# A change to a kernel

A Trainium2 kernel in raw Bass for eight cores. Each change is traced through the code before it is run; then its result is given, and at the end why.

## The inputs

From the reference program:

~~~python
kernel_name = 'mk_seq_preln_d1_jaxref_2048_32a997'
def setup_inputs(seed: int = 0):
    np.random.seed(seed)
    _w = jnp.asarray
    def _L0_attn_setup():
        import jax, jax.numpy as jnp
        import numpy as np
        D_MODEL = 2048
        D_INNER = 4096
        LN_EPS = 1e-05
        key = jax.random.key(seed)
        k1, k2, k3, k4 = jax.random.split(key, 4)
        B, S = (2, 4096)
        x = jax.random.normal(k1, (B, S, D_MODEL), dtype=jnp.float32)
        gamma = jnp.ones((D_MODEL,), dtype=jnp.float32)
        beta = jnp.zeros((D_MODEL,), dtype=jnp.float32)
        W_in = jax.random.normal(k2, (2 * D_INNER, D_MODEL), dtype=jnp.float32) * 0.02
        W_out = jax.random.normal(k3, (D_MODEL, D_INNER), dtype=jnp.float32) * 0.02
        dt_min, dt_max = (0.001, 0.1)
        dt = jax.random.uniform(k4, (D_INNER,), dtype=jnp.float32) * (dt_max - dt_min) + dt_min
        return {'x': x, 'gamma': gamma, 'beta': beta, 'W_in': W_in, 'W_out': W_out, 'dt': dt}
    _L0_attn_in = _L0_attn_setup()
    def _L0_ffn_setup():
        import jax, jax.numpy as jnp
        import numpy as np
        DIM = 2048
        HID = 5632
        ZERO_POINT = 128.0
        def _qlinear(x, wq, scale):
            W = (wq.astype(jnp.float32) - ZERO_POINT) * scale[:, None]
            return jnp.einsum('bsd,hd->bsh', x, W)
        key = jax.random.key(seed)
        ks = jax.random.split(key, 7)
        B, S = (4, 2048)
        sg = jax.random.uniform(ks[1], (HID,)) * (0.02 / np.sqrt(DIM)) + 0.0001
        su = jax.random.uniform(ks[3], (HID,)) * (0.02 / np.sqrt(DIM)) + 0.0001
        sd = jax.random.uniform(ks[5], (DIM,)) * (0.02 / np.sqrt(HID)) + 0.0001
        return {'x': jax.random.normal(ks[0], (B, S, DIM), dtype=jnp.float32), 'wq_gate': jax.random.randint(ks[2], (HID, DIM), 0, 256, dtype=jnp.int32), 's_gate': sg, 'wq_up': jax.random.randint(ks[4], (HID, DIM), 0, 256, dtype=jnp.int32), 's_up': su, 'wq_down': jax.random.randint(ks[6], (DIM, HID), 0, 256, dtype=jnp.int32), 's_down': sd}
    _L0_ffn_in = _L0_ffn_setup()
    _d = {
        "L0_attn_x": _L0_attn_in["x"],
        "L0_attn_gamma": _L0_attn_in["gamma"],
        "L0_attn_beta": _L0_attn_in["beta"],
        "L0_attn_W_in": _L0_attn_in["W_in"],
        "L0_attn_W_out": _L0_attn_in["W_out"],
        "L0_attn_dt": _L0_attn_in["dt"],
        "L0_ffn_wq_gate": _L0_ffn_in["wq_gate"],
        "L0_ffn_s_gate": _L0_ffn_in["s_gate"],
        "L0_ffn_wq_up": _L0_ffn_in["wq_up"],
        "L0_ffn_s_up": _L0_ffn_in["s_up"],
        "L0_ffn_wq_down": _L0_ffn_in["wq_down"],
        "L0_ffn_s_down": _L0_ffn_in["s_down"],
    }
    _x0 = _d["L0_attn_x"]
    _d["L0_attn_x"] = jax.random.normal(jax.random.fold_in(jax.random.key(seed), 1), (4, 8192, 2048), dtype=_x0.dtype)
    del _x0
    return _d
~~~

## The kernel

This version passes the check below. Parts that the changes do not touch are left out, as marked.

~~~python
import math
import numpy as np
import concourse.bass as bass
import concourse.mybir as mybir
from concourse.bass_utils import run_bass_kernel_spmd
from concourse.alu_op_type import AluOpType as OP
F32 = mybir.dt.float32
BF16 = mybir.dt.bfloat16
I32 = mybir.dt.int32
AF = mybir.ActivationFunctionType
AX = mybir.AxisListType.X
NCORES = 8
TPC = 4096
T = 1024
HT = 512
NS = TPC // T
D = 2048
ND = 16
NZ = 32
H = 5632
NH = 44
EPS = 1e-5
NWB = 7
NXS = 5
# ... lines 25 to 28 left out
MMT = 0.2155
MAGIC = 0x5F3759DF
class Plan:
# ... lines 32 to 34 left out
    def op(self, eng, key, fn, waits=(), lab=None, sem=None):
        self.n += 1
        self.q[eng].append((key, self.n, fn, tuple(waits), lab, sem))
    def settle(self):
        self.at, cnt = {}, {}
        for eng, ops in self.q.items():
            ops.sort(key=lambda o: (o[0], o[1]))
            for key, n, fn, waits, lab, sem in ops:
                if sem is None and (eng != "pe" or lab is not None):
                    sem_, step = eng, 1
                elif sem is not None:
                    sem_, step = sem, 16
# ... lines 47 to 49 left out
                if lab is not None:
                    assert lab not in self.at, lab
                    self.at[lab] = (sem_, cnt[sem_], key, n)
        self.total = cnt
        for eng, ops in self.q.items():
            for key, n, fn, waits, lab, sem in ops:
                for w in waits:
                    assert self.at[w][2:] < (key, n), (eng, lab, w, key, self.at[w])
    def emit(self, eng, E, sems):
        seen, own = {}, 0
        for key, n, fn, waits, lab, sem in self.q[eng]:
# ... lines 61 to 65 left out
            compute = sem is None and eng in ("dve", "act", "pool")
# ... lines 67 to 70 left out
            if sem is not None:
                ins.then_inc(sems[sem], 16)
            elif eng != "pe" or lab is not None:
                ins.then_inc(sems[eng], 1)
                own += 1
def build_program():
    nc = bass.Bass("TRN2", target_bir_lowering=False, dynamic_dma_scratch_size=4096)
    x_in = nc.dram_tensor("x", [NS, ND, 128, T], F32, kind="ExternalInput")
    xr_in = nc.dram_tensor("xr", [NS, 8, 128, D], F32, kind="ExternalInput")
    idm_in = nc.dram_tensor("idm", [128, 128], F32, kind="ExternalInput")
    out_hbm = nc.dram_tensor("out", [NS, ND, 128, T], F32, kind="ExternalOutput")
    winT = nc.dram_tensor("winT", [2 * NZ, 128, D], F32, kind="ExternalInput")
    woutT = nc.dram_tensor("woutT", [2 * ND, 128, D], F32, kind="ExternalInput")
    wqg = nc.dram_tensor("wqg", [NH, 128, D], I32, kind="ExternalInput")
    wqu = nc.dram_tensor("wqu", [NH, 128, D], I32, kind="ExternalInput")
    wqd = nc.dram_tensor("wqd", [4 * ND, 128, 11 * 128], I32, kind="ExternalInput")
    sg_in = nc.dram_tensor("sgc", [128, NH], F32, kind="ExternalInput")
    su_in = nc.dram_tensor("suc", [128, NH], F32, kind="ExternalInput")
    sd_in = nc.dram_tensor("sdc", [128, ND], F32, kind="ExternalInput")
    gc_in = nc.dram_tensor("gcc", [128, ND], F32, kind="ExternalInput")
    bc_in = nc.dram_tensor("bcc", [128, ND], F32, kind="ExternalInput")
    dtc_in = nc.dram_tensor("dtc", [128, NZ], F32, kind="ExternalInput")
    win_s = nc.dram_tensor("win_s", [2 * NZ, 128, D], BF16, kind="Internal")
# ... lines 94 to 99 stand in the diff
    xc_s = nc.dram_tensor("xc_s", [NS, 8, 128, 7 * HT], BF16, kind="Internal")
    P = Plan()
    import contextlib
    with contextlib.ExitStack() as st:
        def sb(name, shape, dt):
            return st.enter_context(nc.sbuf_tensor(name, shape, dt))
        ar = sb("ar", [128, 68480], BF16)
        wb = [sb(f"wb{i}", [128, D], BF16) for i in range(NWB)]
        xs = [sb(f"xs{i}", [128, T], F32) for i in range(NXS)]
        tbb = sb("tbb", [128, 2 * T], F32)
        tb = [tbb[:, 0:T], tbb[:, T:2 * T]]
        gs = [sb(f"gs{i}", [128, T], F32) for i in range(4)]
        mu = sb("mu", [128, T], F32)
        r1 = sb("r1", [128, T], F32)
        ac = sb("ac", [128, T], F32)
        mr = gs[3]
        ones = sb("ones", [128, 128], F32)
# ... lines 117 to 119 left out
        sdt = sb("sdt", [128, ND], F32)
        gct = sb("gct", [128, ND], F32)
        bct = sb("bct", [128, ND], F32)
        dtw = sb("dtw", [128, NZ], F32)
        sm = sb("sm", [128, 4], F32)
        idf = sb("idf", [128, 128], F32)
        cols = sb("cols", [128, 76], F32)
        pp = [st.enter_context(nc.psum_tensor(f"pp{i}", [128, T], F32)) for i in range(4)]
        xnT = ar[:, 0:ND * T]
        QB, AB, OB = ND * T, 28672, 61440
        def actv(h, lo=0, hi=T):
            return ar[:, AB + h * T + lo:AB + h * T + hi]
        qi_f = [ar[:, QB + i * 4096:QB + (i + 1) * 4096].bitcast(F32) for i in range(NQI)]
        qb = [ar[:, QB + i * 2816:QB + (i + 1) * 2816].bitcast(I32) for i in range(3)]
        qa = [ar[:, QB + 8448 + i * 1408:QB + 8448 + (i + 1) * 1408] for i in range(2)]
        qo = [ar[:, OB + i * 1408:OB + (i + 1) * 1408] for i in range(5)]
        cm = [cols[:, 0:8], cols[:, 8:16]]
        cr = [cols[:, 16:24], cols[:, 24:32]]
        cv, cy, ct = cols[:, 32:40], cols[:, 40:48], cols[:, 48:56]
        vp = [cols[:, 56:64], cols[:, 64:72]]
        cp = cols[:, 72:76]
        xnat = [ar[:, AB + t * 4096:AB + (t + 1) * 4096].bitcast(F32) for t in range(8)]
        xnn = [x[:, :].bitcast(BF16) for x in (xs[0], xs[1], xs[2], xs[3], tb[0], tb[1], ac, r1)]
        idb = gs[3][:, 512:576].bitcast(BF16)
        dmb = [gs[3][:, 0:128], gs[3][:, 128:256]]
        bnb = gs[3][:, 256:280]
        mv = gs[3][:, 288:304]
        def xc(i, k):
            o = (k * 7 + i - 1) * HT
            return ar[:, o:o + HT]
        def xq(i):
            return tbb[:, (i - 1) * HT // 2:i * HT // 2].bitcast(BF16)
        def ax(i, j):
            o = AB + ((i - 1) * NJ + j) * HT
# ... lines 154 to 160 stand in the diff
                     + [f"xl{i}" for i in range(NXS)] + [f"xw{i}" for i in range(NXS)])
        sems = {n: st.enter_context(nc.semaphore("s_" + n)) for n in sem_names}
        P.op("pool", -1001, lambda E: E.dma_start(dtw[:, :], dtc_in[:, :]), lab="cdw", sem="cdw")
        consts = [(idf, idm_in), (gct, gc_in), (bct, bc_in), (sgt, sg_in), (sut, su_in), (sdt, sd_in)]
        for i, (t_, h_) in enumerate(consts):
            P.op("pool", -1000 + i, lambda E, t_=t_, h_=h_: E.dma_start(t_[:, :], h_[:, :]),
                 lab="cst" if i == len(consts) - 1 else None, sem="cst")
        P.op("dve", -1000, lambda E: E.memset(ones[:, :], 1.0 / D), lab="ones")
        P.op("dve", -999, lambda E: E.memset(m128[:, :], -128.0), lab="m128")
        P.op("act", -99, lambda E: E.activation(idb, idf[:, :], AF.Copy), ["cst"], "idb")
        dps = pp[0]
        P.op("dve", -98, lambda E: E.tensor_reduce(sm[:, 0:1], dtw[:, :], AX, OP.min), ["cdw"], "dtm0")
        P.op("pe", -97, lambda E: E.matmul(dps[0:1, 0:128], sm[:, 0:1], idf[:, :], start=True, stop=True), ["dtm0", "cst"], "dtrow")
        P.op("dve", -54.4, lambda E: E.tensor_reduce(sm[0:1, 2:3], dps[0:1, 0:128], AX, OP.min), ["dtrow"], "dtm1")
        P.op("pe", -54.3, lambda E: E.matmul(dps[:, 256:257], ones[0:1, :], sm[0:1, 2:3], start=True, stop=True), ["dtm1", "ones"], "dtall")
        P.op("dve", -53.4, lambda E: E.tensor_single_scalar(sm[:, 1:2], dps[:, 256:257], float(D), OP.mult), ["dtall"], "dtmin")
        P.op("act", -53.3, lambda E: E.activation(dtw[:, :], dtw[:, :], AF.Exp, scale=-1.0, bias=sm[:, 1:2]), ["dtmin"], "dtex")
        P.op("dve", -52.4, lambda E: E.tensor_reduce(sm[:, 2:3], dtw[:, :], AX, OP.add), ["dtex"], "dts0")
        P.op("pe", -52.3, lambda E: E.matmul(dps[:, 260:261], ones[:, :], sm[:, 2:3], start=True, stop=True), ["dts0"], "dtsum")
        P.op("dve", -20.5, lambda E: E.reciprocal(sm[:, 3:4], dps[:, 260:261]), ["dtsum"], "dtrec")
        P.op("dve", -20.4, lambda E: E.tensor_scalar(dtw[:, :], dtw[:, :], sm[:, 3:4], 1.0 / D, OP.mult, OP.mult), (), "dtw")
        clock = {"t": 0.0, "u": 0}
        free = {}
        def unit(dur):
            u = clock["u"]
            clock["u"] += 1
            t = clock["t"]
            clock["t"] = t + dur
            return u, t, t + dur
        slabs = []
        def slab_use(src, n, kept, t0, t1, last):
            slabs.append((src, n, kept, t0, t1, last))
            return len(slabs) - 1
        def mm_unit(parts, moving, mwait):
            nk = sum(p[3] for p in parts)
            u, t0, t1 = unit(2 * nk * MMT)
            ps = pp[u % 4]
            t = t0
            done = 0
            for kind, idx, k0, n in parts:
                te = t + 2 * n * MMT
                g = slab_use({"win": win_s, "wout": wout_s}[kind][idx], D, [f"st:{kind}:{idx}"], t, te, f"su{len(slabs)}")
                for j in range(n):
                    for hf in range(2):
                        k = k0 + j
                        waits = [f"sl{g}"] if j == 0 and hf == 0 else []
                        if done == 0 and hf == 0 and u >= 4:
                            waits.append(free[u - 4])
                        if hf == 0 and mwait(k) is not None:
                            waits.append(mwait(k))
                        last = j == n - 1 and hf == 1
                        P.op("pe", t + (2 * j + hf) * MMT,
                             lambda E, ps=ps, hf=hf, g=g, j=j, k=k, a=done == 0, z=done == nk - 1: E.matmul(
                                 ps[:, hf * HT:(hf + 1) * HT], wb[g % NWB][:, j * 128:(j + 1) * 128],
                                 moving(k, hf), start=a, stop=z),
                             waits, f"su{g}" if last else None)
                    done += 1
                t = te
            return u, ps, f"su{g}", t1
        phase = {"two": False}
        sets = {"v": 0}
        set_free = {}
        def take_set():
            v = sets["v"]
            sets["v"] = v + 1
            if v >= 3:
                return v, pp[v % 3], set_free[v - 3]
            return v, pp[v % 3], [free[max(u for u in free if u % 4 == v % 3)]]
        def release(u, lab):
            if phase["two"]:
# ... lines 231 to 250 stand in the diff
        def place_streams():
            jobs.sort(key=lambda j: j[:2])
            freed = []
            for i, (t, _, src, waits, use) in enumerate(jobs):
                s = i % NXS
                tl = t - 25.0
                w = list(waits)
                if i >= NXS:
                    labs, tf = freed[i - NXS]
                    w += labs if isinstance(labs, list) else [labs]
# ... lines 261 to 282 stand in the diff
                    P.op("dve", t, lambda E: E.tensor_tensor(xs[s][:, :], xs[s][:, :], mu[:, :], OP.subtract),
                         [ld, f"{tag}mu"], f"{tag}c{c}")
                    P.op("act", t + .5, lambda E: E.activation(xs[s][:, :], xs[s][:, :], AF.Square), [f"{tag}c{c}"], f"{tag}q{c}")
                    if c == 0:
                        P.op("dve", t + 3, lambda E: E.tensor_copy(ac[:, :], xs[s][:, :]), [f"{tag}q{c}"], f"{tag}v{c}")
                    else:
                        P.op("dve", t + 3, lambda E: E.tensor_tensor(ac[:, :], ac[:, :], xs[s][:, :], OP.add),
                             [f"{tag}q{c}"], f"{tag}v{c}")
                    return f"{tag}v{c}", t + 3
# ... lines 292 to 317 stand in the diff
                hold = {}
                def one(i, sl, ld, t_, k=k, hold=hold, h=0):
                    hold[h] = sl
                    c = 2 * (k % 2) + h
                    P.op("act", t_ + h * .1, lambda E: E.activation(xs[sl][:, :], xs[sl][:, :], AF.Identity, accum_out=cp[:, c:c + 1]),
                         [ld], f"ss{s}:{k}:{h}")
                    if h == 1:
                        P.op("dve", t_ + 3.0, lambda E: E.tensor_scalar(nm[:, k:k + 1], cp[:, c - 1:c], cp[:, c:c + 1], -1.0 / D,
                                                                      OP.add, OP.mult), [f"ss{s}:{k}:1"], f"nm{s}:{k}")
                        for g in range(2):
                            z = hold[g]
                            P.op("act", t_ + 6.0 + g * .1, lambda E, z=z, g=g: E.activation(
                                xs[z][:, :], xs[z][:, :], AF.Square, bias=nm[:, k:k + 1], accum_out=vp[g][:, k:k + 1]),
                                [f"nm{s}:{k}"], f"sv{s}:{k}:{g}")
                    return f"sv{s}:{k}:{h}", t_ + 6.2
                stream(t + k * dt - .001, xr_in[s, k, :, 0:T], ["T0"], one)
                stream(t + k * dt, xr_in[s, k, :, T:D], ["T0"], lambda i, sl, ld, t_, one=one: one(i, sl, ld, t_, h=1))
            t += 7 * dt + 9.0
# ... lines 336 to 359 stand in the diff
                    return f"xn{s}:{c}", t + 1
                return f
            for c in range(ND):
                stream(t + c * dt, x_in[s, c], [], use(c))
        xp = [gs[0], gs[1]]
        xp_free = [[], []]
        def ln2_apply(s, t0, dt, zdone):
            for k in range(8):
                t = t0 + k * dt
                for i in range(2):
                    sl = i
                    c = k + 8 * i
                    P.op("sp", t - .55 * dt + i * .1, lambda E, sl=sl, c=c: E.dma_start(xp[sl][:, :], x2_s[s, c]),
                         [f"x2w{s}:{c}"] + xp_free[sl], f"xp{s}:{c}", f"xp{sl}")
# ... lines 374 to 380 stand in the diff
                P.op("act", t + 2.1, lambda E, x=x22, k=k: E.activation(xc(5, k), x, AF.Copy), [f"xh{s}:{k + 8}"], f"xa{s}:{k}")
                for n, (i, p, q, op_) in enumerate([(1, x11, x22, OP.add), (3, x12, x22, OP.subtract), (4, x21, x11, OP.subtract),
                                                    (6, x11, x12, OP.add), (7, x21, x22, OP.add)]):
                    P.op("dve", t + .5 + n * .01, lambda E, i=i, p=p, q=q, op_=op_, k=k: E.tensor_tensor(xc(i, k), p, q, op_),
                         zdone, f"xv{s}:{k}" if n == 4 else None)
                for i in range(2):
                    xp_free[i] = [f"xv{s}:{k}", f"xa{s}:{k}"]
        def ln2_keep(s, t0, dt):
            for k in range(8):
                t = t0 + k * dt
                hold = {}
                def first(i, sl, ld, t_, k=k, hold=hold):
                    hold["a"] = (sl, ld)
                    return [f"xv{s}:{k}", f"xa{s}:{k}"], t_ + .5 * dt
                def second(i, sl, ld, t_, k=k, hold=hold):
                    tiles = [hold["a"], (sl, ld)]
# ... lines 397 to 403 stand in the diff
                    P.op("act", t_ + .2 * dt, lambda E: E.activation(xq(2), x11, AF.Copy), [f"xh{s}:{k}"] + kept)
                    P.op("act", t_ + .23 * dt, lambda E: E.activation(xq(5), x22, AF.Copy), [f"xh{s}:{k + 8}"], f"xa{s}:{k}")
                    for n, (i, p, q, op_) in enumerate([(1, x11, x22, OP.add), (3, x12, x22, OP.subtract), (4, x21, x11, OP.subtract),
                                                        (6, x11, x12, OP.add), (7, x21, x22, OP.add)]):
                        P.op("dve", t_ + (.2 + n * .05) * dt, lambda E, i=i, p=p, q=q, op_=op_: E.tensor_tensor(xq(i), p, q, op_),
                             kept, f"xv{s}:{k}" if n == 4 else None)
                    P.op("pool", t_ + .5 * dt, lambda E: E.dma_start(xc_s[s, k], tbb[:, 0:7 * HT // 2].bitcast(BF16)),
                         [f"xv{s}:{k}", f"xa{s}:{k}"], f"xcw{s}:{k}", f"xv{k % 2}")
                    return [f"xv{s}:{k}", f"xa{s}:{k}"], t_ + .5 * dt
                stream(t - .001, x2_s[s, k], [f"x2w{s}:{k}"], first)
                stream(t, x2_s[s, k + 8], [f"x2w{s}:{k + 8}"], second)
        def ln2_load(s, t, dt, w):
            for k in range(8):
                P.op("sp", t + k * dt, lambda E, k=k: E.dma_start(ar[:, k * 7 * HT:(k + 1) * 7 * HT], xc_s[s, k]),
                     w + [f"xcw{s}:{k}"], f"xk{s}:{k}", f"xk{k}")
        q_freed = []
        def staging(t, src):
# ... lines 421 to 428 left out
            P.op("sp", tl, lambda E: E.dma_start(qi_f[s], src), ws, f"q{i}", f"qi{s}")
            return qi_f[s], f"q{i}"
        MS = [(0, 5), (0, 2), (1, 5), (1, 2), (0, 1), (1, 1), (0, 3), (0, 4), (1, 3), (1, 4), (0, 6), (0, 7), (1, 6), (1, 7)]
        groups = [("gu", p, g) for p in range(NP2) for g in range(2)] + [("dn", q * NDP + d, 0) for q in range(2) for d in range(NDP)]
        def stored(kind, a, g, i):
            return f"st:{kind}:{a}:{g}:{i}"
        def dst_of(kind, a, g, i):
            if kind == "gu":
# ... lines 437 to 442 left out
        def convert(j, t, dt):
            kind, a, g = groups[j]
# ... lines 445 to 455 left out
            before = {0: ["c6"], 1: ["c7"], 2: ["c6"], 3: ["c2"]}
            for m, b in enumerate([0, 3, 1, 2]):
                N = 4 * j + m
                tc = t + m * .25 * dt
                lab = f"{name[b]}:{j}"
# ... lines 461 to 532 left out
        def first_half(h, by_dve, t_col, t_norm, t_tr):
            lo = 4 * h
# ... lines 535 to 549 left out
            for c in range(ND):
                ps = pp[c % 4][:, HT:T]
                w = [f"xn0:{h}:{c - 4}"] if c >= 4 else ([f"xn0:0:{12 + c}"] if h else [])
                for i in range(4):
                    P.op("pe", t_tr + c * .45 + i * .1, lambda E, ps=ps, i=i, c=c: E.matmul(
                        ps[:, i * 128:(i + 1) * 128], xnn[lo + i][:, c * 128:(c + 1) * 128], idb, start=True, stop=True),
                        w + ["idb"] + [f"nz{t}" for t in range(lo, lo + 4)] if i == 0 else [], f"tr{h}:{c}" if i == 3 else None)
                dst = xnT[:, c * T + h * HT:c * T + (h + 1) * HT]
                if c % 2:
                    P.op("dve", t_tr + c * .45 + .4, lambda E, ps=ps, dst=dst, c=c: E.tensor_scalar(
                        dst, ps, gct[:, c:c + 1], bct[:, c:c + 1], OP.mult, OP.add), [f"tr{h}:{c}", "cst"], f"xn0:{h}:{c}")
                else:
                    P.op("act", t_tr + c * .45 + .4, lambda E, ps=ps, dst=dst, c=c: E.activation(
                        dst, ps, AF.Identity, scale=gct[:, c:c + 1], bias=bct[:, c:c + 1]), [f"tr{h}:{c}", "cst"], f"xn0:{h}:{c}")
# ... lines 564 to 571 left out
        P.op("pe", -11.9, lambda E: E.matmul(pp[0][:, HT:HT + 128], idb, idb, start=True, stop=True), ["xn0:0:12"], "T0")
        first = []
        for i in range(4):
            u, _, _ = unit(0)
            d = 16 * MMT
            g = slab_use(win_s[i], D, [f"st:win:{i}"], i * d, 21.5 + (i + 1) * d, f"su{len(slabs)}")
            for hf in range(2):
                for k in range(ND):
                    t = (21.5 if hf else 0.0) + i * d + k * MMT
                    w = [f"xn0:{hf}:{k}"] if i == 0 else []
                    if (i, hf, k) == (0, 0, 0):
                        w.append("dtrec")
                    if k == 0:
                        w += [f"xn0:1:{12 + i}"] if hf else [f"sl{g}"]
                    last = k == ND - 1
                    P.op("pe", t, lambda E, u=u, g=g, hf=hf, k=k: E.matmul(
                        pp[u][:, hf * HT:(hf + 1) * HT], wb[g % NWB][:, k * 128:(k + 1) * 128], xnT[:, k * T + hf * HT:k * T + (hf + 1) * HT],
                        start=k == 0, stop=k == ND - 1), w, (f"su{g}" if hf else f"h0:{i}") if last else None)
# ... lines 590 to 623 stand in the diff
                z_last[s] = gu[2]
            to0 = clock["t"]
            if nxt:
                ln1_apply(s + 1, to0 + 9.0, 12.0, [z_last[s]])
            for d in range(ND):
                u, ps, lab, t1 = mm_unit([("wout", 2 * d, 0, 16), ("wout", 2 * d + 1, 16, 16)], a_moving,
# ... lines 630 to 637 stand in the diff
                            P.op("dve", t + 6.4, lambda E: E.tensor_copy(tb[1], xs[sl][:, :]), [f"asw{s - 1}"] if s else [f"tr1:{ND - 1}"], f"as{s}:{d}")
                        else:
                            P.op("dve", t + 6.4, lambda E: E.tensor_tensor(tb[1], tb[1], xs[sl][:, :], OP.add), (), f"as{s}:{d}")
                        P.op("pool", t + 5.7, lambda E: E.dma_start(x2_s[s, d], xs[sl][:, :]), [f"x2{s}:{d}"],
                             f"x2w{s}:{d}", f"xw{sl}")
                        if d == ND - 1:
                            P.op("pool", t + 7.0, lambda E: E.dma_start(acc_s[s], tb[1]), [f"as{s}:{d}"], f"asw{s}", "aw")
                        return [f"x2w{s}:{d}", f"as{s}:{d}"], t + 13.0
                    return f
                stream(t1 - 5.0, x_in[s, d], [], use())
                free[u] = f"x2{s}:{d}"
            s_out_last[s] = lab
            if s:
                conv_at += [(tz0 + 12.0 * (s == 1), to0, 18 if s == NS - 1 else 17)]
                if nxt:
                    conv_at += [(to0, clock["t"], 4)]
            if s == NS - 1:
# ... lines 655 to 663 left out
        phase["two"] = True
        last_gate = f"ac{NS - 1}:{NZ - 1}:1"
        RT = [gs[0][:, 0:HT], gs[0][:, HT:T], gs[1][:, 0:HT], gs[1][:, HT:T]]
        r_free = [[last_gate] for _ in range(4)]
        r_rot = [0]
        z_free = [[free[max(u for u in free if u % 4 == 3)]] for _ in range(2)]
        u11, g12, g21, g11 = gs[2][:, 0:HT], gs[2][:, HT:T], gs[3][:, 0:HT], gs[3][:, HT:T]
        def duo(tag, nk, late, moving, mwait, slab_of):
            sets_ = [take_set() for _ in range(2)]
# ... lines 673 to 685 left out
            for n in range(14):
                key, src, ncol, kept, off, opens, closes = slab_of(n, *MS[n])
# ... lines 688 to 696 left out
            for n, k0, k1 in runs:
# ... lines 698 to 701 left out
                sl, off = first[n, "g"]
                for k in range(k0, k1):
                    w = list(mwait(i, k))
# ... lines 705 to 770 left out
        def dn_duo(s, q, w):
# ... lines 772 to 775 left out
            def mwait(i, k):
                return [(f"ca{s}:" if i in (2, 5) else f"cv{s}:") + str(q * NJ + k)]
            X, Y, R, te = duo(tag, NJ, w == 0, ax, mwait, slab_of)
            dst = y_s if q == 0 else out_hbm
            for g in range(2):
                d = 2 * w + g
                r, ri = R[g]
                lo, hi = slice(0, HT), slice(HT, T)
                def rows(dd, first, early, late, g=g, r=r, d=d):
                    src = x2_s[s, dd] if q == 0 else y_s[s, dd]
                    kept = f"x2w{s}:{dd}" if q == 0 else f"yw{s}:{dd}"
                    sd = sdt[:, dd:dd + 1]
                    def use(i, sl, ld, t):
                        def add(at, half, ps, ws, lab):
                            v = xs[sl][:, half]
                            P.op("dve", at, lambda E: E.scalar_tensor_tensor(v, ps, sd, v, OP.mult, OP.add), ws, lab)
                        add(te[g, 1] + .4 + .1 * (dd >= 8), first, r, [ld, f"rr{tag}:{g}", "cst"], f"pr{tag}:{dd}")
                        (eh, eb, el, em), (lh, lb, ll, lm) = early, late
                        add(te[g, em] + .1, eh, eb, [f"m{tag}:{g}:{em}"], el)
                        add(te[g, lm] + .1, lh, lb, [f"m{tag}:{g}:{lm}"], ll)
                        done = f"{'yw' if q == 0 else 'ow'}{s}:{dd}"
                        P.op("pool", te[g, lm] + .6, lambda E: E.dma_start(dst[s, dd], xs[sl][:, :]), [ll], done, f"xw{sl}")
                        return done, te[g, lm] + 8.0
                    stream(te[g, 1] + .3 + .01 * (dd >= 8), src, [kept], use)
                rows(d, lo, (hi, X[g], f"e12{tag}:{g}", 3), (lo, Y[g], f"e11{tag}:{g}", 7))
                rows(d + 8, hi, (lo, Y[g], f"e21{tag}:{g}", 4), (hi, X[g], f"e22{tag}:{g}", 6))
                r_free[ri] = [f"pr{tag}:{d + 8}"]
            return f"m{tag}:1:7"
        xp_free[0] = xp_free[1] = [last_gate]
# ... lines 805 to 811 stand in the diff
            tag = f"f{s + 1}"
            src = [x2_s[s + 1, c] for c in range(ND)] if nxt else None
            wx = lambda c, s=s: [f"x2w{s + 1}:{c}"]
# ... lines 815 to 834 stand in the diff
        for i in range(direct):
            bf, n, kept, t0, t1, last = slabs[i]
            src = winT[i] if i < 2 * NZ else woutT[i - 2 * NZ]
            t = t0 - 14.0
            view, ld = staging(t, src)
            slot = wb[i % NWB]
            w = [ld] + ([slabs[i - NWB][5]] + slabs[i - NWB][2] if i >= NWB else [])
            if i % 2:
                P.op("act", t, lambda E, slot=slot, view=view: E.activation(slot[:, :], view, AF.Copy, bias=0.0, scale=1.0),
                     w, f"sl{i}")
            else:
                P.op("dve", t, lambda E, slot=slot, view=view: E.tensor_copy(slot[:, :], view), w, f"sl{i}")
            q_freed.append((f"sl{i}", t))
            P.op("pool", t + 1, lambda E, bf=bf, slot=slot: E.dma_start(bf, slot[:, :]), [f"sl{i}"], kept[0], f"ws{i % NWB}")
        for g in range(direct, len(slabs)):
            src, n, kept, t0, t1, last = slabs[g]
            before = slabs[g - NWB]
            w = [before[5]] + kept + (before[2] if g - NWB < direct else [])
            P.op("sp", before[4] + .001, lambda E, g=g, src=src, n=n: E.dma_start(wb[g % NWB][:, 0:n], src),
                 w, f"sl{g}", f"wb{g % NWB}")
        place_streams()
        P.settle()
        with nc.Block() as blk:
            @blk.gpsimd
            def _(e):
                for s in sems.values():
                    e.sem_clear(s)
        with nc.Block() as blk:
            @blk.sync
            def _(e):
                P.emit("sp", e, sems)
            @blk.tensor
            def _(e):
                P.emit("pe", e, sems)
            @blk.vector
            def _(e):
                P.emit("dve", e, sems)
            @blk.scalar
            def _(e):
                P.emit("act", e, sems)
            @blk.gpsimd
            def _(e):
# ... lines 877 to 917 left out
~~~

## The check

Each version is built for the chip and then run in the instruction-level simulator with its race detector on. The run must end, and the outputs must be finite and agree with the reference within bounds. A version can fail by a data race, a semaphore race, a deadlock, NaN or inf, wrong values, a read of memory that it has not written, or a refusal by the build. The simulator fills memory that was never written with NaN and refuses most reads of bytes that still belong to an earlier tile.

## Change 1, to the kernel above

~~~diff
--- before.py
+++ after.py
@@ -94,6 +94,8 @@
     wout_s = nc.dram_tensor("wout_s", [2 * ND, 128, D], BF16, kind="Internal")
     wgu_s = nc.dram_tensor("wgu_s", [NP2, 7, 128, D], BF16, kind="Internal")
     wdn_s = nc.dram_tensor("wdn_s", [2 * NDP, 7, 128, NJ * 128], BF16, kind="Internal")
+    vec_s = nc.dram_tensor("vec_s", [NS, 32, 128], F32, kind="Internal")
+    vec2_s = nc.dram_tensor("vec2_s", [NS, 16, 128], F32, kind="Internal")
     acc_s = nc.dram_tensor("acc_s", [NS, 128, T], F32, kind="Internal")
     x2_s = nc.dram_tensor("x2_s", [NS, ND, 128, T], F32, kind="Internal")
     y_s = nc.dram_tensor("y_s", [NS, ND, 128, T], F32, kind="Internal")
@@ -154,7 +156,7 @@
             return ar[:, o:o + HT]
         def gh(i):
             return gs[i // 2][:, (i % 2) * HT:(i % 2 + 1) * HT]
-        sem_names = (["pe", "dve", "act", "pool", "cst", "cdw", "aw", "al"] + [f"xi{i}" for i in range(8)]
+        sem_names = (["pe", "dve", "act", "pool", "cst", "cdw", "aw", "al", "vo", "vmu", "vr", "vs", "vmr"] + [f"xi{i}" for i in range(8)]
                      + [f"wb{i}" for i in range(NWB)] + [f"ws{i}" for i in range(NWB)]
                      + [f"qi{i}" for i in range(NQI)] + [f"qb{i}" for i in range(3)] + [f"qs{i}" for i in range(5)]
                      + [f"xp{i}" for i in range(2)] + [f"xk{i}" for i in range(8)] + ["xv0", "xv1"]
@@ -231,20 +233,32 @@
                 set_free[u] = [lab]
             else:
                 free[u] = lab
-        def stat_unit(src_label):
+        def pe_slot(dur):
             if phase["two"]:
                 u, ps, w = take_set()
                 t0 = clock["t"]
-                t1 = clock["t"] = t0 + 8 * MMT
+                clock["t"] = t0 + dur
             else:
-                u, t0, t1 = unit(8 * MMT)
+                u, t0, _ = unit(dur)
                 ps, w = pp[u % 4], ([free[u - 4]] if u >= 4 else [])
-            name = f"sm{src_label}"
-            for hf in range(2):
-                P.op("pe", t0 + hf, lambda E, ps=ps, hf=hf: E.matmul(
-                    ps[:, hf * HT:(hf + 1) * HT], ones[:, :], ac[:, hf * HT:(hf + 1) * HT], start=True, stop=True),
-                    [src_label, "ones"] + w if hf == 0 else [], name if hf == 1 else None)
-            return u, ps, name, t1 + 1
+            return u, ps, w, t0
+        def column_sums(src_label, dst, lab, w2=()):
+            u, ps, w, t0 = pe_slot(2.0)
+            for j in range(8):
+                P.op("pe", t0 + .2 * j, lambda E, j=j: E.matmul(ps[:, j:j + 1], ac[:, j * 128:(j + 1) * 128], ones[:, 0:1], start=True, stop=True),
+                     [src_label, "ones"] + w if j == 0 else [], f"pe{lab}" if j == 7 else None)
+            P.op("dve", t0 + 2.1, lambda E: E.tensor_copy(dst, ps[:, 0:8]), [f"pe{lab}"] + list(w2), lab)
+            release(u, lab)
+            return t0 + 2.1
+        def rows_out(lab, src, n, rows, dst, w):
+            u, ps, wp, t0 = pe_slot(.6)
+            P.op("pe", t0, lambda E: E.matmul(ps[0:n, 0:128], src, idf[:, :], start=True, stop=True), w + wp, f"pt{lab}")
+            P.op("act", t0 + .7, lambda E: E.activation(rows[0:n, :], ps[0:n, 0:128], AF.Copy), [f"pt{lab}"], f"pr{lab}")
+            release(u, f"pr{lab}")
+            P.op("pool", t0 + 1.2, lambda E: E.dma_start(dst, rows[0:n, :]), [f"pr{lab}"], f"vo{lab}", "vo")
+            return t0 + 1.2
+        def spread(lab, t, dst, src, sem, w):
+            P.op("sp", t, lambda E: E.dma_start(dst[:, :], src.rearrange("a p -> (a p)").unsqueeze(0).broadcast_to([128, T])), w, lab, sem)
         jobs = []
         def stream(t, src, waits, use):
             jobs.append((t, len(jobs), src, waits, use))
@@ -261,22 +275,36 @@
                     tl = min(max(tl, tf + 0.001), t - .5)
                 P.op("sp", tl, lambda E, s=s, src=src: E.dma_start(xs[s][:, :], src), w, f"x{i}", f"xl{s}")
                 freed.append(use(i, s, f"x{i}", t))
-        def rsqrt(ve, y, t, lab, w=()):
-            yi = y[:, :].bitcast(I32)
-            P.op("dve", t, lambda E: E.tensor_single_scalar(yi, ve[:, :].bitcast(I32), 1, OP.logical_shift_right))
+        def newton(v, y, c, t, w, lab):
+            yi = y.bitcast(I32)
+            P.op("dve", t, lambda E: E.tensor_single_scalar(yi, v.bitcast(I32), 1, OP.logical_shift_right), w)
             P.op("dve", t + .01, lambda E: E.tensor_scalar(yi, yi, -1.0, float(MAGIC), OP.mult, OP.add))
             for i in range(3):
-                P.op("dve", t + .1 + i / 10, lambda E: E.tensor_tensor(tb[0][:, :], y[:, :], y[:, :], OP.mult), w)
-                P.op("dve", t + .13 + i / 10, lambda E: E.scalar_tensor_tensor(
-                    tb[0][:, :], tb[0][:, :], -0.5, ve[:, :], OP.mult, OP.mult))
-                P.op("dve", t + .16 + i / 10, lambda E: E.scalar_tensor_tensor(
-                    y[:, :], tb[0][:, :], 1.5, y[:, :], OP.add, OP.mult), (), lab if i == 2 else None)
+                P.op("dve", t + .02 + i / 30, lambda E: E.tensor_tensor(c, y, y, OP.mult))
+                P.op("dve", t + .03 + i / 30, lambda E: E.scalar_tensor_tensor(c, c, -0.5, v, OP.mult, OP.mult))
+                P.op("dve", t + .04 + i / 30, lambda E: E.scalar_tensor_tensor(y, c, 1.5, y, OP.add, OP.mult), (), lab if i == 2 else None)
         def acc_load(s, t, w):
             P.op("sp", t, lambda E: E.dma_start(ac[:, :], acc_s[s]), [f"asw{s}"] + w, f"alf{s}", "al")
-        def ln_mean(tag):
-            u, ps, lab, t1 = stat_unit(f"al{tag}")
-            P.op("act", t1 + .1, lambda E: E.activation(mu[:, :], ps[:, :], AF.Identity), [lab], f"{tag}mu")
-            release(u, f"{tag}mu")
+        def ln2_tiles():
+            if phase["two"]:
+                return tbb[:, 1792:1824], tbb[:, 1824:1952]
+            return tb[0][:, 0:32], tb[0][:, 128:256]
+        def ln2_mean(tag, w=()):
+            vc, _ = ln2_tiles()
+            column_sums(f"al{tag}", vc[:, 0:8], f"cm{tag}", w)
+        def ln2_mean_out(s, tag, w):
+            vc, rt = ln2_tiles()
+            t = rows_out(f"m{tag}", vc[:, 0:8], 8, rt, vec2_s[s, 0:8], [f"cm{tag}"])
+            spread(f"{tag}mu", t + 8.0, mu, vec2_s[s, 0:8], "vmu", [f"vom{tag}"] + w)
+        def ln2_var(tag):
+            vc, _ = ln2_tiles()
+            t = column_sums(f"{tag}v{ND - 1}", vc[:, 16:24], f"cv{tag}")
+            P.op("dve", t + .1, lambda E: E.tensor_single_scalar(vc[:, 16:24], vc[:, 16:24], EPS, OP.add))
+            newton(vc[:, 16:24], vc[:, 8:16], vc[:, 24:32], t + .2, (), f"cr{tag}")
+        def ln2_var_out(s, tag, w):
+            vc, rt = ln2_tiles()
+            t = rows_out(f"r{tag}", vc[:, 8:16], 8, rt, vec2_s[s, 8:16], [f"cr{tag}"])
+            spread(f"{tag}r1", t + 8.0, r1, vec2_s[s, 8:16], "vr", [f"vor{tag}"] + w)
         def ln_var(tag, t, dt, src, w):
             def use(c):
                 def f(i, s, ld, t):
@@ -292,26 +320,12 @@
                 return f
             for c in range(ND):
                 stream(t + c * dt, src[c], w(c), use(c))
-        def ln_rstd(tag, w=()):
-            u, ps, lab, t1 = stat_unit(f"{tag}v{ND - 1}")
-            P.op("dve", t1 + .1, lambda E: E.tensor_single_scalar(ac[:, :], ps[:, :], EPS, OP.add), [lab], f"{tag}ve")
-            release(u, f"{tag}ve")
-            rsqrt(ac, r1, t1 + 1, f"{tag}r1", w)
-            return t1 + 8
         def ln1_columns(s, lo, hi, t, w, later):
             v, c = cv[:, lo:hi], ct[:, lo:hi]
-            def newton(v, y, t, w, lab):
-                yi = y.bitcast(I32)
-                P.op("dve", t, lambda E: E.tensor_single_scalar(yi, v.bitcast(I32), 1, OP.logical_shift_right), w)
-                P.op("dve", t + .01, lambda E: E.tensor_scalar(yi, yi, -1.0, float(MAGIC), OP.mult, OP.add))
-                for i in range(3):
-                    P.op("dve", t + .02 + i / 30, lambda E: E.tensor_tensor(c, y, y, OP.mult))
-                    P.op("dve", t + .03 + i / 30, lambda E: E.scalar_tensor_tensor(c, c, -0.5, v, OP.mult, OP.mult))
-                    P.op("dve", t + .04 + i / 30, lambda E: E.scalar_tensor_tensor(y, c, 1.5, y, OP.add, OP.mult), (), lab if i == 2 else None)
             P.op("dve", t, lambda E: E.tensor_scalar(vp[0][:, lo:hi], v, 1.0 + EPS, EPS * EPS, OP.mult, OP.add), w)
-            newton(vp[0][:, lo:hi], cy[:, lo:hi], t + .01, (), f"col{s}:{lo}")
+            newton(vp[0][:, lo:hi], cy[:, lo:hi], c, t + .01, (), f"col{s}:{lo}")
             P.op("dve", later, lambda E: E.tensor_single_scalar(v, v, EPS, OP.add))
-            newton(v, cr[s % 2][:, lo:hi], later + .01, (), None)
+            newton(v, cr[s % 2][:, lo:hi], c, later + .01, (), None)
         def ln1_stats(s, t, dt):
             nm = cm[s % 2]
             for k in range(8):
@@ -336,24 +350,20 @@
             P.op("dve", t, lambda E: E.tensor_tensor(cv, vp[0], vp[1], OP.add), [f"sv{s}:7:1"])
             P.op("dve", t + .01, lambda E: E.tensor_single_scalar(cv, cv, 1.0 / D, OP.mult))
             ln1_columns(s, 0, 8, t + .02, (), t + 7.0)
-        def spread(name, col, dst, sign, before, w=()):
-            u, t0, t1 = unit(8 * .27)
-            ps = pp[u % 4]
-            P.op("dve", t0 - 6.0, lambda E: E.tensor_tensor(
-                tb[0].rearrange("p (a b) -> p a b", a=8), idf[:, :].unsqueeze(1).to_broadcast([128, 8, 128]),
-                col.unsqueeze(2).to_broadcast([128, 8, 128]), OP.mult), list(before) + list(w), f"dg{name}")
-            for j in range(8):
-                P.op("pe", t0 + j * .27, lambda E, j=j: E.matmul(ps[:, j * 128:(j + 1) * 128], ones[:, :],
-                                                                tb[0][:, j * 128:(j + 1) * 128], start=True, stop=True),
-                     [f"dg{name}", "ones", free[u - 4]] if j == 0 else [], f"sp{name}" if j == 7 else None)
-            P.op("act", t1 + .1, lambda E: E.activation(dst[:, :], ps[:, :], AF.Identity, scale=sign * float(D)), [f"sp{name}"], f"bc{name}")
-            free[u] = f"bc{name}"
-            return [f"sp{name}"]
+        def ln1_gather(s, t):
+            vc = tb[0][:, 0:32]
+            nm, r = cm[s % 2], cr[s % 2]
+            P.op("dve", t, lambda E: E.tensor_single_scalar(vc[:, 0:8], nm, -1.0, OP.mult), ["tr1:15"] if s == 0 else [])
+            P.op("dve", t + .01, lambda E: E.tensor_copy(vc[:, 8:16], cy))
+            P.op("dve", t + .02, lambda E: E.tensor_single_scalar(vc[:, 16:24], r, 1.0, OP.add))
+            P.op("dve", t + .03, lambda E: E.tensor_tensor(vc[:, 24:32], vc[:, 0:8], r, OP.mult), (), f"vc{s}")
+        def ln1_out(s):
+            return rows_out(f"a{s}", tb[0][:, 0:32], 32, tb[0][:, 128:256], vec_s[s], [f"vc{s}"])
         def ln1_apply(s, t, dt, zdone):
             def use(c):
                 def f(i, sl, ld, t):
-                    P.op("dve", t, lambda E: E.tensor_tensor(xs[sl][:, :], xs[sl][:, :], mu[:, :], OP.subtract), [ld, f"bcmu{s}"])
-                    P.op("dve", t + .1, lambda E: E.tensor_tensor(xs[sl][:, :], xs[sl][:, :], r1[:, :], OP.mult), [f"bcr{s}"], f"xm{s}:{c}")
+                    P.op("dve", t, lambda E: E.tensor_tensor(xs[sl][:, :], xs[sl][:, :], mu[:, :], OP.subtract), [ld, f"mu{s}"])
+                    P.op("dve", t + .1, lambda E: E.tensor_tensor(xs[sl][:, :], xs[sl][:, :], r1[:, :], OP.mult), [f"r12{s}"], f"xm{s}:{c}")
                     P.op("act", t + 1, lambda E: E.activation(xnT[:, c * T:(c + 1) * T], xs[sl][:, :], AF.Identity,
                                                               scale=gct[:, c:c + 1], bias=bct[:, c:c + 1]),
                          [f"xm{s}:{c}", "cst"] + zdone, f"xn{s}:{c}")
@@ -374,7 +384,7 @@
                     P.op("dve", t + i * .2, lambda E, sl=sl: E.tensor_tensor(xp[sl][:, :], xp[sl][:, :], mu[:, :], OP.subtract),
                          [f"xp{s}:{c}"])
                     P.op("dve", t + .1 + i * .2, lambda E, sl=sl: E.tensor_tensor(xp[sl][:, :], xp[sl][:, :], r1[:, :], OP.mult),
-                         [], f"xh{s}:{c}")
+                         [f"f{s}r1"], f"xh{s}:{c}")
                 a, b = xp
                 x11, x12, x21, x22 = a[:, 0:HT], a[:, HT:T], b[:, 0:HT], b[:, HT:T]
                 P.op("act", t + 2, lambda E, x=x11, k=k: E.activation(xc(2, k), x, AF.Copy), [f"xh{s}:{k}"] + zdone)
@@ -397,7 +407,7 @@
                     for n, (z, l) in enumerate(tiles):
                         P.op("dve", t_ + n * .06 * dt, lambda E, z=z: E.tensor_tensor(xs[z][:, :], xs[z][:, :], mu[:, :], OP.subtract), [l])
                         P.op("dve", t_ + (n * .06 + .03) * dt, lambda E, z=z: E.tensor_tensor(xs[z][:, :], xs[z][:, :], r1[:, :], OP.mult),
-                             [], f"xh{s}:{k + 8 * n}")
+                             [f"f{s}r1"], f"xh{s}:{k + 8 * n}")
                     a, b = xs[tiles[0][0]], xs[tiles[1][0]]
                     x11, x12, x21, x22 = a[:, 0:HT], a[:, HT:T], b[:, 0:HT], b[:, HT:T]
                     kept = [f"xcw{s}:{k - 1}"] if k else []
@@ -590,34 +600,42 @@
             first.append((u, pp[u], (f"h0:{i}", f"su{g}"), ((i + 1) * d, 21.5 + (i + 1) * d)))
         clock["t"] = 21.5 + 64 * MMT
         conv_at = []
-        sp_last = []
         for s in range(NS):
             tz0 = clock["t"] if s else 0.0
             nxt = s + 1 < NS
             step = 2 * 32 * MMT
             if nxt:
                 ln1_stats(s + 1, tz0 + 40.0, 38.0)
+                ln1_gather(s + 1, tz0 + 40.0 + 7 * 38.0 + 9.0 + 8.0)
+                if s == 0:
+                    ln1_gather(0, 63.0)
             else:
                 acc_load(0, tz0 + 2.0, [f"x2{s - 1}:{ND - 1}"])
-                ln_var("f0", tz0 + 35.0, 18.0, [x2_s[0, c] for c in range(ND)], lambda c: [f"x2w0:{c}"])
+                ln_var("f0", tz0 + 58.0, 16.0, [x2_s[0, c] for c in range(ND)], lambda c: [f"x2w0:{c}"])
             for e in range(NZ):
                 if s == 0 and e < 2:
                     gate_block(0, e, first[2 * e], first[2 * e + 1])
                     continue
+                if s == 0 and e == 6:
+                    ln1_out(0)
+                if nxt and e == 25:
+                    t = ln1_out(s + 1)
+                    was = [f"xm{s}:15"] if s else ["tr1:15"]
+                    spread(f"mu{s + 1}", t + 8.0, mu, vec_s[s + 1, 0:8], "vmu", [f"voa{s + 1}"] + was)
+                    spread(f"r12{s + 1}", t + 8.1, r1, vec_s[s + 1, 8:16], "vr", [f"voa{s + 1}"] + was)
                 if not nxt and e == 1:
-                    ln_mean("f0")
+                    ln2_mean("f0")
+                if not nxt and e == 2:
+                    ln2_mean_out(0, "f0", [f"xm{s}:15"])
                 if not nxt and e == 25:
-                    ln_rstd("f0")
-                if e == 26:
-                    P.op("dve", clock["t"] - 7.0, lambda E, s=s: E.tensor_single_scalar(ct, cr[s % 2], 1.0, OP.add))
-                    sp_last = spread(f"s{s}", ct, ac, 1.0, sp_last)
+                    ln2_var("f0")
+                if not nxt and e == 26:
+                    ln2_var_out(0, "f0", [f"xm{s}:15"])
                 if e == 27:
-                    P.op("dve", clock["t"] - 7.0, lambda E, s=s: E.tensor_tensor(ct, cr[s % 2], cm[s % 2], OP.mult))
-                    sp_last = spread(f"mr{s}", ct, mr, -1.0, sp_last)
-                if e == 28 and nxt:
-                    sp_last = spread(f"mu{s + 1}", cm[(s + 1) % 2], mu, -1.0, sp_last)
-                if e == 29 and nxt:
-                    sp_last = spread(f"r{s + 1}", cy, r1, 1.0, sp_last)
+                    t = clock["t"]
+                    was = [f"voa{s}"] + ([f"x2{s - 1}:15"] if s else ["tr1:15"])
+                    spread(f"S{s}", t, ac, vec_s[s, 16:24], "vs", was + ([] if nxt else ["pecvf0"]))
+                    spread(f"MR{s}", t + .1, mr, vec_s[s, 24:32], "vmr", was)
                 zu = mm_unit([("win", 2 * e, 0, 16)], z_moving, lambda k: f"xn{s}:{k}" if s else None)
                 gu = mm_unit([("win", 2 * e + 1, 0, 16)], z_moving, lambda k: None)
                 gate_block(s, e, zu, gu)
@@ -630,8 +648,8 @@
                                          lambda k: f"ac{s}:{k}:1")
                 def use(d=d, ps=ps, lab=lab, s=s):
                     def f(i, sl, ld, t):
-                        P.op("dve", t, lambda E: E.tensor_tensor(xs[sl][:, :], xs[sl][:, :], ac[:, :], OP.mult), [ld, f"bcs{s}"])
-                        P.op("dve", t + .1, lambda E: E.tensor_tensor(xs[sl][:, :], xs[sl][:, :], mr[:, :], OP.subtract), [f"bcmr{s}"])
+                        P.op("dve", t, lambda E: E.tensor_tensor(xs[sl][:, :], xs[sl][:, :], ac[:, :], OP.mult), [ld, f"S{s}"])
+                        P.op("dve", t + .1, lambda E: E.tensor_tensor(xs[sl][:, :], xs[sl][:, :], mr[:, :], OP.subtract), [f"MR{s}"])
                         P.op("dve", t + 5.2, lambda E: E.tensor_tensor(xs[sl][:, :], xs[sl][:, :], ps[:, :], OP.add),
                              [lab], f"x2{s}:{d}")
                         if d == 0:
@@ -805,7 +823,6 @@
         ln2_apply(0, conv_to + 16.0, 24.0, [z_last[NS - 1]] + conv_done)
         gates = [f"x2{NS - 1}:{ND - 1}"]
         war = [s_out_last[NS - 1]] + kept_done
-        tb_free = sp_last + [f"asw{NS - 1}"]
         r_free[:] = [xp_free[0]] * 4
         for s in range(NS):
             nxt = s + 1 < NS
@@ -815,20 +832,23 @@
             for q in range(2):
                 t0 = clock["t"]
                 if nxt and q == 0:
-                    acc_load(s + 1, t0 + .5, [f"f{s}r1" if s else f"x2{NS - 1}:{ND - 1}"])
-                    ln_var(tag, t0 + 32.0, 13.0, src, wx)
+                    acc_load(s + 1, t0 + .5, [f"pecvf{s}", f"x2{NS - 1}:{ND - 1}"])
+                    ln_var(tag, t0 + 76.0, 10.4, src, wx)
                 if nxt and q == 1:
                     ln2_keep(s + 1, t0 + 4.0, 29.0)
                 for j in range(NJ):
                     if nxt and j == 1 and q == 0:
-                        ln_mean(tag)
+                        ln2_mean(tag, [] if s else [f"asw{NS - 1}"])
+                    if nxt and j == 2 and q == 0:
+                        ln2_mean_out(s + 1, tag, [f"xh{s}:15"])
                     gates, zl = gu_pair(s, q, j, gates, war)
                 if nxt and q == 1:
                     ln2_load(s + 1, clock["t"] + 1.0, 12.0, [zl])
                 for w in range(NDP // 2):
+                    if nxt and q == 0 and w == 0:
+                        ln2_var(tag)
                     if nxt and q == 0 and w == 1:
-                        ln_rstd(tag, tb_free)
-                        tb_free = [f"xcw{s + 1}:7"]
+                        ln2_var_out(s + 1, tag, [f"xh{s}:15"])
                     dl = dn_duo(s, q, w)
                 war = [dl]
         direct = 2 * NZ + 2 * ND
~~~

### Trace

1. The hunks in order.
- Two internal DRAM tensors, `vec_s` [4,32,128] and `vec2_s` [4,16,128].
- Five DMA semaphores: `vo`, `vmu`, `vr`, `vs`, `vmr`.
- `stat_unit` becomes `pe_slot`, `column_sums`, `rows_out` and a broadcast `spread`, which use PSUM units `pp`, `tb[0]` columns, the pool queue and the SP queue.
- `rsqrt`, `ln_mean` and `ln_rstd` become `newton` and the `ln2_*` helpers on 8-column tiles.
- The inner `newton` moves out and takes `c`.
- The PE `spread` goes. `ln1_gather` and `ln1_out` come, on `tb[0][:,0:32]` and `tb[0][:,128:256]`.
- `ln1_apply` waits on `mu{s}` and `r12{s}`. Both ln2 apply paths wait on `f{s}r1`.
- The s loop places gathers before the e loop, and column sums, row stores and spreads at e = 1, 2, 6, 25, 26 and 27.
- The x2 step waits on `S{s}` and `MR{s}`.
- `tb_free` goes; phase two gets new `acc_load` waits and new call places.

2. Shapes. NS = 4096/1024 = 4. `column_sums` multiplies `ac[:, j*128:(j+1)*128]` as stationary with `ones[:, 0:1]`. Column j of `ps` then holds the sum over partitions divided by D, for tokens j*128+p. Eight single columns with `start=True` in one bank clear only written-bits, not data, as the Trainium skill's PSUM page states, and none of them accumulates. Legal.

3. `rows_out` computes `src`.T @ `idf`, so `ps[0:n, 0:128]` has row j holding tokens j*128 to j*128+127. Flattening 8 rows gives the 1024 tokens in order, which is what `spread` broadcasts to 128 partitions. ACT takes PSUM to SBUF before the DMA, so no DMA touches PSUM. Values agree: `vc` holds mean (0:8), `cy` (8:16), r+1 (16:24) and mean*r (24:32). The old spreads gave the same with signs -1, 1, 1, -1.

4. Does `ln1_gather` read finished columns? For s+1 its key is tz0+40+266+9+8 = tz0+323. `ln1_stats` ends with t = tz0+315 and writes `cr` from t+7.01 to about t+7.13, on DVE too. `cr[s % 2]` is complete first. The DVE helper for s = 0 runs at 63.0; lines 535 to 549, which fill the columns of the first slab, are left out.

5. Are the wait keys ordered for `settle`? The s = 0 clock starts the e loop at 21.5+64*.2155 = 35.3 and each e takes 13.79, so e = 6 falls near 90, after the gather at 63. For s = 1, `ln1_out` at e = 25 falls near 353, after 323. `mu1` follows about 9 later on SP. Ordered.

6. Overwrites of `mu`, `r1`, `ac`, `mr`. For s > 0 `mu{s+1}` and `r12{s+1}` wait on `xm{s}:15`, which covers the last DVE readers of both; for s = 0 they wait on `tr1:15`. `S{s}` and `MR{s}` wait on `x2{s-1}:15`, and for s = 3 `S3` adds `pecvf0`, the last PE read of `ac`. In phase two `acc_load` waits on `pecvf{s}` and `x2{NS - 1}:15`, while the new mean and r1 wait on `xh{s}:15`. These close.

7. Phase-two tiles are `tbb[:,1792:1824]` and `tbb[:,1824:1952]`. `xq(7)` ends at 7*512/2 = 1792, so they do not overlap `xq`. They lie in `tb[1]`, whose last DMA is `asw3`; `ln2_mean(tag, ... [f"asw{NS - 1}"])` waits for that on the first use. Closed.

8. Is `vc` overwritten before the PE has read it? `vc1` (DVE, 323) follows `pta0` (PE, e = 6). `free[u]` holds `pra0`, on which PE unit u+4 waits, and the DVE work of later blocks needs those PE results. Ordered, as far as the printed lines go.

9. Is the row tile `tb[0][:,128:256]` free when ACT writes it again? Its reader is the pool DMA `E.dma_start(dst, rows[0:n, :])`, label `vo{lab}`. The writer is `E.activation(rows[0:n, :], ps[0:n, 0:128], AF.Copy), [f"pt{lab}"]`, which waits only on its own transpose. Any protection must come through something that waited on the earlier `vo` label.

10. Pairs for step 9.
- a1 to a2: `mu1` on SP waits `voa1`, DVE in `ln1_apply` waits `mu1`, and `xn1`, PE and `pra2` follow. Ordered.
- a2 to a3: the same through `mu2`.
- a3 to mf0: through `mu3`.
- mf0 to rf0: through `f0mu`, `ln_var` and `cvf0`.
- Later pairs: through `f{s}r1` and `f{s}mu`.
- a0 to a1: `voa0` is waited on by name only in `was = [f"voa{s}"] + ...`, that is by `S0` and `MR0` at e = 27.

11. Follow a0 to a1. `ln1_out(0)` at e = 6 issues `voa0`, which reads partitions 0..31 of `tb[0][:,128:256]`; `vo` goes to 16. `ln1_out(1)` at e = 25 has `w = ["vc1"]`. `vc1` is a DVE label whose gather takes no wait when s = 1 (`["tr1:15"] if s == 0 else []`). `pta1` adds a PSUM release, and `pra1` then overwrites the same 32 rows. `mu1` waits `voa1` (`vo` 32) only after `pra1`, and `S0` comes later still, near 380. Nothing before `pra1` observes `vo`. The label is new and absent from the unchanged left-out lines, and `Plan.op` takes explicit waits only.

12. Could another DMA of the pool queue supply the order? Weight stores on that queue are waited for between e = 6 and e = 25. The Trainium skill's DMA page says DMAs on one engine or queue are not ordered by completion, and that the ordering an author has is the completion semaphore. So a later store's count does not prove that `voa0` has read its rows. About 260 µs separate the two on the schedule, so the values would be right in practice, but no edge orders them.

13. Is shared `vo` a semaphore race? SP's first wait on it is `mu1` at 32, which needs both `voa0` and `voa1` in full. `S0` needs 16, which is already exceeded. Later row stores are separated by spreads that waited. That closes. The other four semaphores each have one spread in flight at a time, with a consumer before the next.

14. Weighing. Arithmetic, operand legality and the later reuse pairs hold. The one uncovered access is ACT `pra1` writing the row tile that pool DMA `voa0` reads, with no wait on `voa0` ahead of it. It exists on every schedule as a missing edge, though far apart in time. The forecast is a data race report on `tb[0][0:32,128:256]`. What remains for a pass is a detector that credits the pool queue with completion order.

Verdict before the run: it fails with a data race (chance of passing: 29 in 100).

### Result

The version passed the check. It also gave the right result on a Trainium2 chip.

## Why change 1 passed

A near version failed with a data race:

~~~text
RaceCondition: Single-core race (core 0)
WRITE(tbb) without proper synchronization with prior op READ(tbb) that updates s_aw to 64, but this WRITE only waited on s_aw >= 48. The prior op is SDMA packets on SWDGE queue 0 (qPoolDynamic) engines 0,1,2,3,4,5,6,7,8,9,10,11,12,13,14,15 (#596 on engine 0).
Prior Instruction I-55024 :  PL DMACopy out=[dt.float32@acc_s_set+393216:[[1024, 128], [1, 1024]]] in=[dt.float32@tbb_set+1024:[[2048, 128], [1, 1024]]] queue=qPoolDynamic mode=Copy oob_is_err=True cce_op=AluOpType.bypass single_packet=False ant_dge_precooked=False  update:S[s_aw]+=16
[cut]
~~~

From that version to this one:

~~~diff
--- before.py
+++ after.py
@@ -243,10 +243,10 @@
                 ps, w = pp[u % 4], ([free[u - 4]] if u >= 4 else [])
             return u, ps, w, t0
-        def column_sums(src_label, dst, lab):
+        def column_sums(src_label, dst, lab, w2=()):
             u, ps, w, t0 = pe_slot(2.0)
             for j in range(8):
                 P.op("pe", t0 + .2 * j, lambda E, j=j: E.matmul(ps[:, j:j + 1], ac[:, j * 128:(j + 1) * 128], ones[:, 0:1], start=True, stop=True),
                      [src_label, "ones"] + w if j == 0 else [], f"pe{lab}" if j == 7 else None)
-            P.op("dve", t0 + 2.1, lambda E: E.tensor_copy(dst, ps[:, 0:8]), [f"pe{lab}"], lab)
+            P.op("dve", t0 + 2.1, lambda E: E.tensor_copy(dst, ps[:, 0:8]), [f"pe{lab}"] + list(w2), lab)
             release(u, lab)
             return t0 + 2.1
@@ -290,7 +290,7 @@
                 return tbb[:, 1792:1824], tbb[:, 1824:1952]
             return tb[0][:, 0:32], tb[0][:, 128:256]
-        def ln2_mean(tag):
+        def ln2_mean(tag, w=()):
             vc, _ = ln2_tiles()
-            column_sums(f"al{tag}", vc[:, 0:8], f"cm{tag}")
+            column_sums(f"al{tag}", vc[:, 0:8], f"cm{tag}", w)
         def ln2_mean_out(s, tag, w):
             vc, rt = ln2_tiles()
@@ -839,5 +839,5 @@
                 for j in range(NJ):
                     if nxt and j == 1 and q == 0:
-                        ln2_mean(tag)
+                        ln2_mean(tag, [] if s else [f"asw{NS - 1}"])
                     if nxt and j == 2 and q == 0:
                         ln2_mean_out(s + 1, tag, [f"xh{s}:15"])
~~~

The access that could most easily have broken is the phase-two column tile. `tbb[:,1792:1824]` lies in `tb[1]`, which the pool DMA `E.dma_start(acc_s[s], tb[1])` still reads. `ln2_mean(tag, [] if s else [f"asw{NS - 1}"])` makes the DVE copy of the column sums wait for the last such store. Later copies follow it on DVE.

The near version had no `w2`. Its message names a read of `tbb` into `acc_s` that takes `s_aw` to 64 (four stores of 16), and a write that had waited only to 48, which is what `as3:0` obtains through `asw2`. The cut message does not print the write; it is likely the copy to `vc[:, 0:8]`.

The row tile suspected in the trace is covered, likely by the weight stores. The Trainium skill's DMA page says that when a later descriptor of one queue on one engine completes, an earlier one has finished reading. `voa0` is such a read. With 32 and 128 partitions, both transfers use all 16 engines. ACT's conversions wait for stores queued after `voa0`, through `slabs[i - NWB][2]`, well before `pra1`. That the detector credits this is inferred from the pass.

The trace in hindsight. Step 12 went wrong: "So a later store's count does not prove that `voa0` has read its rows." The cited page grants that order for reads, and `voa0` only has to finish reading. Step 11's "Nothing before `pra1` observes `vo`" is true of the label but was taken for a missing order.

The printed keys would have shown it. `voa0` has pool key about 91.7; slab 14's store comes at about 91.9. Slab 21 is odd, so ACT converts it, at about 139, waiting for that store; `pra1` stands near 354. Step 14's "missing edge" on every schedule falls with this. Step 9 was already too narrow for the same reason: "Any protection must come through something that waited on the earlier `vo` label" leaves out a wait on a later store of the same queue.

Step 5 calls the 353 case "s = 1"; it is the s = 0 pass, e = 25, storing rows for token block 1. Step 8 closes on loosely named dependences. Step 7 was right and closes the fault the near version had.

To carry over. When a buffer read by a DMA is rewritten, look also for a completed later DMA on the same queue and all the same engines: it proves the earlier read done. Where no later one is waited for, as at `tb[1]` here, wait for the store's own count.
